# A change to a kernel

A Trainium2 kernel in raw Bass. Each change is traced through the code before it is run; then its result is given, and at the end why.

## The inputs

From the reference program:

~~~python
kernel_name = 'mk_lm_tower_d1_tok_ids768_r4_343781'
~~~

The reference program's inputs, by name, type and shape:

~~~text
x: int32 [8, 1024]
L0_tok_weight: float32 [50257, 192]
L0_attn_W_qkv: float32 [192, 576]
L0_attn_b_qkv: float32 [576]
L0_ffn_Wg: float32 [192, 8]
L0_ffn_W1: float32 [8, 192, 768]
L0_ffn_b1: float32 [8, 768]
L0_ffn_W2: float32 [8, 768, 192]
L0_ffn_b2: float32 [8, 192]
~~~

## The kernel

This version passes the check below. Parts that the changes do not touch are left out, as marked.

~~~python
from contextlib import ExitStack
import numpy as np
import concourse.bass as bass
from concourse import mybir
ALU = mybir.AluOpType
ACT = mybir.ActivationFunctionType
F32 = mybir.dt.float32
F16 = mybir.dt.float16
I32 = mybir.dt.int32
U32 = mybir.dt.uint32
AX = mybir.AxisListType
P = 128
ALPHA = 0.99
LN_EPS = 1e-5
WSCALE = 64.0
CH = 4
GT = CH * P
TM = 256
META = 8
NCONST = 688
C_ID, C_UP, C_MASK, C_ONE, C_EX, C_REG, C_TOK, C_TAB, C_PAD = 0, 128, 256, 384, 512, 520, 528, 592, 672
C_ROW, C_VAR, C_OUT, C_POW = 674, 675, 676, 678
# ... lines 23 to 41 left out
def lm_tower(nc, x, emb, w_qkv, b_qkv, wg, w1, b1, w2, b2, consts, out):
    B, S = x.shape
    T = B * S
    D = emb.shape[1]
    E = wg.shape[1]
    H = w1.shape[2]
    K = 2
    NCH = T // P
    D1 = D - P
    HM = H // P
    HB = HM // 2
    CAP = int(1.25 * T * K / E)
    NT = T * K // TM + E
    SURE = T * K // TM
    NTAB = NT + 2
    REGION = T + TM
    ROW = 2 * D + META
    MF = D
    W1C, W2C = 4 * H, 2 * HM * D
    A128 = float(np.float64(np.float32(ALPHA)) ** P)
    assert S == 2 * GT and D1 == 64 and B == E and SURE % 4 == 0 and NT % 2 == 0 and T + TM == out.shape[0]
    disp = nc.dram_tensor("disp", [E * REGION + TM, ROW // 2], I32, kind="Internal").ap()
    with ExitStack() as ctx:
        def sem(name):
            return ctx.enter_context(nc.semaphore(name))
        def sb(name, shape, dt):
            return ctx.enter_context(nc.sbuf_tensor(name, shape, dt))
        def psum(name, shape, dt):
            return ctx.enter_context(nc.psum_tensor(name, shape, dt))
# ... lines 71 to 125 left out
        qs, zs = qzs[:, 0:4, :], qzs[:, 4:8, :]
        pt = sb("pt", [P, CH, P], F32)
        ps = sb("ps", [P, 2, CH, P], F16)
        s32 = sb("s32", [P, 2, D], F32)
        ss = [sb(f"ss{c}", [P, 4, 2 * P], F16) for c in range(CH)]
        x2n = sb("x2n", [P, CH, D], F32)
        x2s = [sb(f"x2s{u}", [P, CH, ROW], F16) for u in range(2)]
        x2f = [x2s[u][:, :, :].rearrange("p c r -> p (c r)").bitcast(F32).rearrange("p (c r) -> p c r", c=CH) for u in range(2)]
        x2i = [x2s[u][:, :, :].rearrange("p c r -> p (c r)").bitcast(I32).rearrange("p (c r) -> p c r", c=CH) for u in range(2)]
        x2t = sb("x2t", [P, 3, GT], F16)
        lg = sb("lg", [P, CH, E], F32)
# ... lines 137 to 159 left out
        past = xn[1][:, :, :].rearrange("p a b -> p (a b)")[:, 0:NTAB * E].rearrange("p (a b) -> p a b", b=E)
        prod = x2n[:, :, :].rearrange("p a b -> p (a b)")[:, 0:NTAB * E].rearrange("p (a b) -> p a b", b=E)
        tab_e = sb("tab_e", [P, NTAB], F32)
        tab_ew = sb("tab_ew", [P, NTAB], F32)
# ... lines 164 to 238 left out
        s_qh_ok = sem("qh_ok")
        s_ql_ok = sem("ql_ok")
        s_p_full = sem("p_full")
        s_pt_ok = sem("pt_ok")
        s_ph_ok = sem("ph_ok")
        s_pl_ok = sem("pl_ok")
        s_s_full = sem("s_full")
# ... lines 246 to 250 left out
        s_a_full = sem("a_full")
        s_h2_ok = sem("h2_ok")
        s_bn2_ok = sem("bn2_ok")
        s_mv2_ok = sem("mv2_ok")
        s_rstd2_ok = sem("rstd2_ok")
        s_x2n_ok = sem("x2n_ok")
        s_x2h_ok = sem("x2h_ok")
        s_x2l_ok = sem("x2l_ok")
        s_tp2_full = sem("tp2_full")
        s_tp2_a = sem("tp2_a")
# ... lines 261 to 314 left out
        s_var2_ok = sem("var2_ok")
        s_shift_ok = sem("shift_ok")
        s_shift2_ok = sem("shift2_ok")
        h_ld = [ctx.enter_context(nc.semaphore(f"h_ld{w}")) for w in range(4)]
        out_st = [ctx.enter_context(nc.semaphore(f"out_st{w}")) for w in range(4)]
        slot_st = [ctx.enter_context(nc.semaphore(f"slot_st{u}")) for u in range(2)]
        row_ld = [ctx.enter_context(nc.semaphore(f"row_ld{u}")) for u in range(2)]
        out_add = ctx.enter_context(nc.semaphore("out_add"))
        pad_ld = ctx.enter_context(nc.semaphore("pad_ld"))
        PASSES = ((0, 0), (0, 2), (2, 0), (1, 1), (3, 1))
        PASSES6 = ((0, 0), (0, 2), (2, 0), (1, 1), (1, 3), (3, 1))
        def settle(eng):
            eng.sem_inc(s_settled, 1)
        block = ctx.enter_context(nc.Block())
        def ge(eng, semaphore, value):
            if isinstance(value, int) and value <= 0:
                return
            eng.wait_ge(semaphore, value)
        def pipeline(eng, step):
            step(0, -1, True, True, False, False, False)
            step(0, 0, True, True, True, False, False)
            step(0, 1, True, True, True, True, False)
            with eng.Fori(0, B // 2 - 1) as i:
                for c in range(2, 6):
                    step(i, c, True, True, True, True, True)
            step(0, 2 * B - 2, False, True, True, True, True)
            step(0, 2 * B - 1, False, False, True, True, True)
            step(0, 2 * B, False, False, False, True, True)
            step(0, 2 * B + 1, False, False, False, False, True)
        def over_tiles(eng, tile):
            with eng.Fori(0, SURE // 4) as i:
                for k in range(4):
                    tile(2 * i + k // 2, k % 2)
            with eng.Fori(0, (NT - SURE) // 2) as i:
                has_rows = eng.value_load(live_i[0:1, bass.ds(i, 1)], min_val=0, max_val=1)
                with eng.If(has_rows != 0):
                    for u in range(2):
                        tile(i + SURE // 2, u)
        ADD_FREE = 64
        FREE = 16
        @block.sync
        def _(sp):
            sp.dma_start(cst[:, :], consts).then_inc(s_c_ld, 16)
            sp.dma_start(x_rows[:, :], x.rearrange("b (r p) -> (b r) p", p=P)).then_inc(s_x_ld, 16)
            sp.dma_start(wst[:, 0, :], w_qkv[0:P, :]).then_inc(s_w_ld, 16)
            sp.dma_start(wst[0:D1, 1, :], w_qkv[P:D, :]).then_inc(s_w_ld, 16)
            sp.dma_start(wst[D1:P, 1, :], w_qkv[P:D, :]).then_inc(s_w_ld, 16)
            sp.dma_start(wlast[:, :], w_qkv[D - 1:D, :].to_broadcast([P, 3 * D])).then_inc(s_w_ld, 16)
            for w in range(4):
                sp.sem_inc(out_st[w], FREE)
            sp.wait_ge(s_w_sub, 2)
            for r in (D1 - 1, P - 1):
                sp.dma_start(wst[r:r + 1, 1, :], b_qkv.rearrange("(a n) -> a n", a=1)).then_inc(s_w_bias, 16)
            sp.dma_start(g_st[:, 0, :], wg[0:P, :]).then_inc(s_g_ld, 16)
            sp.dma_start(g_st[0:D1, 1, :], wg[P:D, :]).then_inc(s_g_ld, 16)
            sp.dma_start(g_st[D1:P, 1, :], wg[P:D, :]).then_inc(s_g_ld, 16)
            sp.dma_start(g_last[:, :], wg[D - 1:D, :].to_broadcast([P, E])).then_inc(s_g_ld, 16)
            sp.wait_ge(s_g_sub, 2)
            sp.wait_ge(s_g_z, 1)
            for r in (D1 - 1, P - 1):
                sp.dma_start(g_st[r:r + 1, 1, :], g_zero[0:1, :]).then_inc(s_g_bias, 16)
            for e in range(E):
                sp.dma_start(b2_s[:, e * D:(e + 1) * D], b2[e:e + 1, :].to_broadcast([P, D])).then_inc(s_b2_ld, 16)
            def step(i, n, fetch, rows, attend, route, late):
                g, u, b = 4 * i + n, n % 2, 2 * i + n // 2
                if attend and u == 0:
                    e = b
                    ge(sp, s_e_l1, 2 * e)
                    ge(sp, s_e_l2, e)
                    sp.dma_start(w1_st[:, 0, :], w1[bass.ds(e, 1), 0:P, :].rearrange("e p n -> (e p) n"))\
                        .then_inc(s_e_ld, 16)
                    sp.dma_start(w1_st[0:D1, 1, :], w1[bass.ds(e, 1), P:D, :].rearrange("e p n -> (e p) n"))\
                        .then_inc(s_e_ld, 16)
                    sp.dma_start(w1_st[D1:P, 1, :], w1[bass.ds(e, 1), P:D, :].rearrange("e p n -> (e p) n"))\
                        .then_inc(s_e_ld, 16)
                    sp.dma_start(w1_last[:, :], w1[bass.ds(e, 1), D - 1, :].to_broadcast([P, H])).then_inc(s_e_ld, 16)
                    sp.dma_start(w2_st[:, :].rearrange("p (m n) -> p m n", m=HM),
                                 w2[bass.ds(e, 1), :, :].rearrange("e (m p) n -> p (e m) n", p=P)).then_inc(s_e_ld, 16)
                    sp.wait_ge(s_e_sub, 2 * e + 2)
                    for r in (D1 - 1, P - 1):
                        sp.dma_start(w1_st[r:r + 1, 1, :], b1[bass.ds(e, 1), :]).then_inc(s_e_bias, 16)
                if attend:
                    sp.wait_ge(s_h2_ok, CH * g + CH)
                    sp.dma_start(out[bass.ds(g * GT, GT), :].rearrange("(c p) d -> p c d", p=P),
                                 hr[n % 4][:, :, :]).then_inc(out_st[n % 4], 16)
# ... lines 400 to 410 left out
            def load(i, u):
                sp.wait_ge(s_t_tp, 2 * i + u + 1)
                sp.wait_ge(s_t_w, 2 * i + u + 1)
                first = sp.value_load(tab_row_i[0:1, bass.ds(2 * i + u, 1)], min_val=0, max_val=E * REGION)
                sp.dma_start(xri[u], disp[bass.ds(first, TM), :].rearrange("(h p) c -> p h c", p=P))\
                    .then_inc(row_ld[u], 16)
# ... lines 417 to 432 left out
        def _(pool):
# ... lines 434 to 444 left out
            for q in range(ADD_FREE // 16):
                pool.dma_start(out[T + q * D1:T + (q + 1) * D1, :], out_zero[0:D1, 0, :]).then_inc(out_add, 16)
            def gather(i, n):
                g, u, w, before = 4 * i + n, n % 2, n % 4, i + n // 4
# ... lines 449 to 452 left out
                pool.wait_ge(s_idg_ok, g + 1)
                ge(pool, s_x2n_ok, CH * (g - 3))
                pool.wait_ge(out_st[w], 16 * before + FREE)
                settle(pool)
                for c in range(CH):
                    pool.indirect_dma_start(hr[w][:, c, :], None, emb[:, :],
                                            bass.IndirectOffsetOnAxis(ap=idg[u][:, c:c + 1], axis=0))\
                        .then_inc(h_ld[w], 16)
            def deviation(g, n):
                mv_ok, var_ok, rstd_ok, shift_ok = ((s_mv_ok, s_var_ok, s_rstd_ok, s_shift_ok),
                                                    (s_mv2_ok, s_var2_ok, s_rstd2_ok, s_shift2_ok))[n]
                pool.wait_ge(mv_ok, CH * g + CH)
                settle(pool)
                pool.tensor_scalar(var[n][:, :], mv[n][:, :, 1], LN_EPS, (var_scale, 1.0)[n], ALU.add, ALU.mult)\
                    .then_inc(var_ok, 1)
                pool.tensor_scalar(neg_mean[n][:, :], mv[n][:, :, 0], -1.0, None, ALU.mult).then_inc(var_ok, 1)
                pool.wait_ge(var_ok, 2 * g + 2)
                pool.tensor_tensor(rstd[n][:, :], var[n][:, :], minus_half, ALU.pow).then_inc(rstd_ok, 1)
                pool.wait_ge(rstd_ok, g + 1)
                pool.tensor_tensor(shift[n][:, :], neg_mean[n][:, :], rstd[n][:, :], ALU.mult).then_inc(shift_ok, 1)
            def low_rows(g, u):
                pool.wait_ge(s_xh_ok, g + 1)
                pool.tensor_tensor(xs[u][:, :, 2 * P:3 * P], xn[u][:, :, 0:P], xs[u][:, :, 0:P], ALU.subtract)\
                    .then_inc(s_xl_ok, 1)
                pool.tensor_tensor(xs[u][:, :, D:D + D1 - 1], xn[u][:, :, P:D - 1], xs[u][:, :, P:D - 1],
                                   ALU.subtract).then_inc(s_xl_ok, 1)
            def scatter(u, k):
                for c in range(CH):
                    pool.indirect_dma_start(disp[:, :], bass.IndirectOffsetOnAxis(ap=slot[u][:, k, c:c + 1], axis=0),
                                            x2i[u][:, c, :], None).then_inc(slot_st[u], 16)
            def step(i, n, fetch, rows, attend, route, late):
                g, u, b = 4 * i + n, n % 2, 2 * i + n // 2
                v = 1 - u
                if rows:
                    low_rows(g + 1, v)
                if route:
                    deviation(g - 1, 1)
                if fetch:
                    gather(i, n + 2)
                if late:
                    pool.wait_ge(s_x2l_ok, 2 * (g - 1))
                    pool.wait_ge(s_wt_ok, 5 * (g - 1))
                    pool.wait_ge(s_slot_ok, g - 1)
                    settle(pool)
                    scatter(u, 0)
                if fetch:
                    deviation(g + 2, 0)
                if late:
                    scatter(u, 1)
            pool.wait_ge(s_ids_ok, 1)
            gather(0, 0)
            deviation(0, 0)
            pipeline(pool, step)
            for w in range(4):
                pool.wait_ge(out_st[w], 8 * B + FREE)
            pool.wait_ge(s_m_ok, 1)
            def tile(i, u):
                j = 2 * i + u
                pool.wait_ge(s_t_osum, 2 * j + 4)
                pool.wait_ge(s_t_w, j + 3)
                settle(pool)
                for b in range(2):
                    pool.tensor_scalar(oy[u][:, b, :], osum[u][:, b, :], wfin[u][:, b:b + 1], None, ALU.mult)\
                        .then_inc(s_t_oy, 1)
                pool.wait_ge(s_t_oy, 2 * j + 6)
                pool.wait_ge(out_add, 32 * j + ADD_FREE)
                settle(pool)
                for b in range(2):
                    pool.indirect_dma_start(out[:, :], bass.IndirectOffsetOnAxis(ap=dest[u][:, b:b + 1], axis=0),
                                            oy[u][:, b, :], None, compute_op=ALU.add).then_inc(out_add, 16)
            over_tiles(pool, tile)
        @block.scalar
        def _(act):
            act.wait_ge(s_w_bias, 32)
            act.activation(v_s[:, 0:2, :], wst[:, :, 2 * D:3 * D], ACT.Copy, scale=WSCALE).then_inc(s_v_h, 1)
            act.wait_ge(s_w_a, 1)
            act.activation(a_s[:, 0:2, :], ps_q[:, :, 0:2 * P], ACT.Copy, scale=WSCALE / D ** 0.5).then_inc(s_w_ah, 1)
            act.wait_ge(s_g_bias, 32)
            act.activation(g_s[:, 0:2, :], g_st[:, :, :], ACT.Copy, scale=WSCALE).then_inc(s_g_h, 1)
            def step(i, n, fetch, rows, attend, route, late):
                g, u, b = 4 * i + n, n % 2, 2 * i + n // 2
                v = 1 - u
                states = list(range(4 * u, min(4 * u + 4, 7)))
                def state(k):
                    act.wait_ge(s_s32_ok, 7 * b + k + 1)
                    act.copy(ss[k % CH][:, 0:2, 0:D], s32[:, :, :]).then_inc(s_sh_ok, 1)
                def normalise(g, n, src, dst):
                    shift_ok, xn_ok = ((s_shift_ok, s_xn_ok), (s_shift2_ok, s_x2n_ok))[n]
                    act.wait_ge(shift_ok, g + 1)
                    for c in range(CH):
                        act.activation(dst[:, c, 0:D - 1], src[:, c, 0:D - 1], ACT.Identity, bias=shift[n][:, c:c + 1],
                                       scale=rstd[n][:, c:c + 1]).then_inc(xn_ok, 1)
                def high_sums(a):
                    act.wait_ge(s_z_done, CH * g + 2 * a + 2)
                    act.copy(zs[:, 0:2, 2 * a * P:2 * (a + 1) * P], ps_z[a]).then_inc(s_zh_ok, 1)
                if attend:
                    ge(act, s_z_done, CH * g)
                    for a in range(2):
                        act.wait_ge(s_q_full, 2 * g + a + 1)
                        act.activation(qs[:, a, :], ps_q[:, a, :], ACT.Copy, scale=1.0 / WSCALE).then_inc(s_qh_ok, 1)
                if rows:
                    ge(act, s_xl_ok, 2 * g)
                    normalise(g + 1, 0, hr[(n + 1) % 4], xn[v])
                    act.wait_ge(s_xn_ok, CH * g + 2 * CH)
                    ge(act, s_z_done, CH * g)
                    act.activation(xs[v][:, :, 0:D - 1], xn[v][:, :, 0:D - 1], ACT.Copy).then_inc(s_xh_ok, 1)
                if attend:
                    state(states[0])
                if late:
                    act.wait_ge(s_tp2_full, g - 1)
                    act.copy(x2t[:, :, :], ps_t[:, 0:3, :]).then_inc(s_tp2_a, 1)
                if attend:
                    for a in range(2):
                        act.wait_ge(s_pt_ok, 2 * g + a + 1)
                        act.copy(ps[:, 0, 2 * a:2 * a + 2, :], pt[:, 2 * a:2 * a + 2, :]).then_inc(s_ph_ok, 1)
                    state(states[1])
                    ge(act, s_a_full, 2 * g)
                    high_sums(0)
                    state(states[2])
                if rows:
                    act.wait_ge(s_tp_full, g + 2)
                    act.copy(xt[v][:, :, :], ps_t[:, 0:3, :]).then_inc(s_tp_a, 1)
                if late:
                    act.wait_ge(s_gap_ok, g - 1)
                    act.activation(egap[:, :], gap[:, :], ACT.Exp, scale=1.0 / WSCALE).then_inc(s_egap_ok, 1)
                if attend:
                    high_sums(1)
                if route:
                    ge(act, s_x2l_ok, 2 * (g - 1))
                    normalise(g - 1, 1, hr[(n - 1) % 4], x2n)
                    act.wait_ge(s_x2n_ok, CH * g)
                    act.wait_ge(slot_st[v], 16 * K * CH * (b - 1 + u) + FREE)
                    act.activation(x2s[v][:, :, 0:D - 1], x2n[:, :, 0:D - 1], ACT.Copy).then_inc(s_x2h_ok, 1)
                if attend:
                    for k in states[3:]:
                        state(k)
                if attend and u == 0:
                    act.wait_ge(s_e_bias, 32 * b + 32)
                    act.activation(w1_s[:, bass.ds(b * W1C, 2 * H)], w1_st[:, :, :].rearrange("p a n -> p (a n)"),
                                   ACT.Copy, scale=WSCALE).then_inc(s_e_h1, 1)
                    act.activation(w2_s[:, bass.ds(b * W2C, HM * D)], w2_st[:, :], ACT.Copy, scale=WSCALE)\
                        .then_inc(s_e_h2, 1)
            pipeline(act, step)
            def tile(i, u):
                j = 2 * i + u
                for m in range(HB):
                    act.wait_ge(s_t_h, HB * j + m + 1)
                    act.activation(h32[:, 2 * m:2 * m + 2, :].rearrange("p a b -> p (a b)"), ps_h[m], ACT.Gelu,
                                   scale=1.0 / WSCALE).then_inc(s_t_gelu, 1)
                    act.activation(hs[:, 0, 2 * m:2 * m + 2, :].rearrange("p a b -> p (a b)"), ps_h[m], ACT.Gelu,
                                   scale=1.0 / WSCALE).then_inc(s_t_hh, 1)
            act.wait_ge(s_m_ok, 1)
            over_tiles(act, tile)
        @block.vector
        def _(dve):
            dve.wait_ge(s_x_ld, 16)
            dve.tensor_copy(x_rowsf[:, :], x_rows[:, :]).then_inc(s_xf_ok, 1)
# ... lines 610 to 616 left out
            for u in range(2):
                for c in range(CH):
                    dve.tensor_copy(xn[u][:, c, D - 1:D], row_scale).then_inc(s_c_init, 1)
                dve.memset(x2s[u][:, :, D - 1:D], 1.0).then_inc(s_c_init, 1)
                dve.memset(x2s[u][:, :, 2 * P - 1:2 * P], 0.0).then_inc(s_c_init, 1)
            for c in range(CH):
                dve.memset(ss[c][:, :, :], 0.0).then_inc(s_c_init, 1)
            NINIT = 3 + 2 * (CH + 2) + CH
            dve.wait_ge(s_c_init, NINIT)
            for u in range(2):
                dve.tensor_copy(xs[u][:, :, D - 1:D], xn[u][:, :, D - 1:D]).then_inc(s_c_init, 1)
                dve.wait_ge(s_c_init, NINIT + 2 * u + 1)
                dve.tensor_tensor(xs[u][:, :, 2 * P - 1:2 * P], xn[u][:, :, D - 1:D], xs[u][:, :, D - 1:D], ALU.subtract)\
                    .then_inc(s_c_init, 1)
            dve.wait_ge(s_xtr_full, 1)
            dve.tensor_copy(ids[:, :], ps_g[:, 0:NCH]).then_inc(s_ids_ok, 1)
            dve.wait_ge(s_w_ld, 64)
            for b in range(2):
                dve.tensor_tensor(wst[:, b, :], wst[:, b, :], wlast[:, :], ALU.subtract).then_inc(s_w_sub, 1)
            dve.wait_ge(s_w_tr, 1)
            for t in range(2):
                for m in range(2):
                    r = (P, D1)[m]
                    dve.tensor_copy(wqk_t[0:r, t, m, 0:D], ps_q[0:r, t, m * 2 * P:m * 2 * P + D]).then_inc(s_w_trc, 1)
                    dve.tensor_copy(wqk_t[0:r, t, m, D:2 * P], ps_q[0:r, t, m * 2 * P + P:m * 2 * P + D])\
                        .then_inc(s_w_trc, 1)
            dve.wait_ge(s_v_h, 1)
            dve.scalar_tensor_tensor(v_s[:, 2:4, :], wst[:, :, 2 * D:3 * D], WSCALE, v_s[:, 0:2, :],
                                     ALU.mult, ALU.subtract).then_inc(s_v_l, 1)
            dve.wait_ge(s_w_ah, 1)
            dve.scalar_tensor_tensor(a_s[:, 2:4, :], ps_q[:, :, 0:2 * P], WSCALE / D ** 0.5, a_s[:, 0:2, :],
                                     ALU.mult, ALU.subtract).then_inc(s_w_al, 1)
            dve.wait_ge(s_g_ld, 64)
            for b in range(2):
                dve.tensor_tensor(g_st[:, b, :], g_st[:, b, :], g_last[:, :], ALU.subtract).then_inc(s_g_sub, 1)
            dve.wait_ge(s_g_h, 1)
            dve.scalar_tensor_tensor(g_s[:, 2:4, :], g_st[:, :, :], WSCALE, g_s[:, 0:2, :],
                                     ALU.mult, ALU.subtract).then_inc(s_g_l, 1)
            def statistics(g, n, src):
                bn_ok, mv_ok = ((s_bn_ok, s_mv_ok), (s_bn2_ok, s_mv2_ok))[n]
                for c in range(CH):
                    dve.bn_stats(st[n][:, c, :], src[:, c, :]).then_inc(bn_ok, 1)
                for c in range(CH):
                    dve.wait_ge(bn_ok, CH * g + c + 1)
                    settle(dve)
                    dve.bn_aggr(mv[n][:, c, :], st[n][:, c, :]).then_inc(mv_ok, 1)
            def experts(e, u, part):
                if u == 0:
                    if part < 2:
                        dve.wait_ge(s_e_ld, 80 * e + 80)
                        dve.tensor_tensor(w1_st[:, part, :], w1_st[:, part, :], w1_last[:, :], ALU.subtract)\
                            .then_inc(s_e_sub, 1)
                elif part < 2:
                    dve.wait_ge(s_e_h1, e + 1)
                    dve.scalar_tensor_tensor(w1_s[:, bass.ds(e * W1C + (2 + part) * H, H)], w1_st[:, part, :], WSCALE,
                                             w1_s[:, bass.ds(e * W1C + part * H, H)], ALU.mult, ALU.subtract)\
                        .then_inc(s_e_l1, 1)
                else:
                    dve.wait_ge(s_e_h2, e + 1)
                    dve.scalar_tensor_tensor(w2_s[:, bass.ds(e * W2C + HM * D, HM * D)], w2_st[:, :], WSCALE,
                                             w2_s[:, bass.ds(e * W2C, HM * D)], ALU.mult, ALU.subtract).then_inc(s_e_l2, 1)
            def state(b, k):
                dve.wait_ge(s_s_full, 7 * b + k + 1)
                ge(dve, s_sl_ok, 7 * b + k)
                if k == 0:
                    dve.tensor_copy(s32[:, :, :], ps_s[:, :, 0:D]).then_inc(s_s32_ok, 1)
                else:
                    dve.scalar_tensor_tensor(s32[:, :, :], s32[:, :, :], A128, ps_s[:, :, 0:D],
                                             ALU.mult, ALU.add).then_inc(s_s32_ok, 1)
            def low_state(b, k):
                dve.wait_ge(s_sh_ok, 7 * b + k + 1)
                dve.tensor_tensor(ss[k % CH][:, 2:4, 0:D], s32[:, :, :], ss[k % CH][:, 0:2, 0:D], ALU.subtract)\
                    .then_inc(s_sl_ok, 1)
            def best_two(g, u):
# ... lines 691 to 696 left out
                for c in range(CH):
                    dve.wait_ge(s_top_ok, CH * g + c + 1)
                    settle(dve)
                    dve.max_index(topi[:, c, :], top[:, c, :], lg[:, c, :]).then_inc(s_topi_ok, 1)
                dve.tensor_tensor(gap[:, :], top[:, :, 1], top[:, :, 0], ALU.subtract).then_inc(s_gap_ok, 1)
                dve.wait_ge(s_topi_ok, CH * g + CH)
                dve.tensor_copy(topf[:, :, :], topi[:, :, 0:2].rearrange("p c k -> p k c")).then_inc(s_topf_ok, 1)
# ... lines 704 to 721 left out
                dve.tensor_copy(x2f[u][:, :, MF + 1], prio[:, bass.ds(g * CH, CH)]).then_inc(s_wt_ok, 1)
                dve.tensor_tensor(x2f[u][:, :, MF + 2], egap[:, :], prio[:, bass.ds(g * CH, CH)], ALU.mult)\
                    .then_inc(s_wt_ok, 1)
                dve.tensor_copy(x2f[u][:, :, MF + 3], topf[:, 0, :]).then_inc(s_wt_ok, 1)
                dve.tensor_copy(x2i[u][:, :, MF], tok_i[:, bass.ds(g * CH, CH)]).then_inc(s_wt_ok, 1)
                dve.wait_ge(s_pl_full, g + 1)
                dve.tensor_tensor(place[:, :, :], ps_pl, cst[:, C_REG:C_REG + E].unsqueeze(1).to_broadcast([P, CH, E]),
                                  ALU.add).then_inc(s_place_ok, 1)
                dve.tensor_reduce(hotred[:, :], hot16[:, :, :].rearrange("p c e -> p e c"), AX.X, ALU.add)\
                    .then_inc(s_hred_ok, 1)
                dve.wait_ge(s_place_ok, g + 1)
                for k in range(K):
                    dve.tensor_tensor(placed[:, k, :, :], hot[:, k, :, :], place[:, :, :], ALU.mult)\
                        .then_inc(s_placed_ok, 1)
                dve.wait_ge(s_hred_ok, g + 1)
                dve.tensor_tensor(hotsum[:, :], hotsum[:, :], hotred[:, :], ALU.add).then_inc(s_hsum_ok, 1)
                dve.wait_ge(s_placed_ok, 2 * g + 2)
                dve.tensor_reduce(slotf[:, :, :], placed[:, :, :, :], AX.X, ALU.add).then_inc(s_slotf_ok, 1)
                dve.wait_ge(s_hsum_ok, g + 1)
                dve.tensor_copy(hotsum16[:, :], hotsum[:, :]).then_inc(s_hs16_ok, 1)
                dve.wait_ge(s_slotf_ok, g + 1)
                dve.tensor_copy(slot[u][:, :, :], slotf[:, :, :]).then_inc(s_slot_ok, 1)
            def step(i, n, fetch, rows, attend, route, late):
                g, u, b = 4 * i + n, n % 2, 2 * i + n // 2
                v = 1 - u
                def low_sums(a):
                    dve.wait_ge(s_zh_ok, 2 * g + a + 1)
                    dve.tensor_tensor(zs[:, 2:4, 2 * a * P:2 * (a + 1) * P], ps_z[a],
                                      zs[:, 0:2, 2 * a * P:2 * (a + 1) * P], ALU.subtract).then_inc(s_zl_ok, 1)
                def outputs(a):
                    dve.wait_ge(s_a_full, 2 * g + a + 1)
                    for c in range(2 * a, 2 * a + 2):
                        dve.scalar_tensor_tensor(hr[n % 4][:, c, :], ps_y[a][:, c % 2, 0:D], out_scale, hr[n % 4][:, c, :],
                                                 ALU.mult, ALU.add).then_inc(s_h2_ok, 1)
                if attend:
                    for a in range(2):
                        dve.wait_ge(s_qh_ok, 2 * g + a + 1)
                        dve.scalar_tensor_tensor(qs[:, 2 + a, :], ps_q[:, a, :], 1.0 / WSCALE, qs[:, a, :],
                                                 ALU.mult, ALU.subtract).then_inc(s_ql_ok, 1)
                    state(b, 4 * u)
                if route:
                    dve.wait_ge(s_h2_ok, CH * g)
                    statistics(g - 1, 1, hr[(n - 1) % 4])
                if attend:
                    for a in range(2):
                        dve.wait_ge(s_p_full, g + 1)
                        dve.tensor_tensor(pt[:, 2 * a:2 * a + 2, :], ps_p[:, 2 * a:2 * a + 2, :],
                                          tri.unsqueeze(1).to_broadcast([P, 2, P]), ALU.mult).then_inc(s_pt_ok, 1)
                    low_state(b, 4 * u)
                    for a in range(2):
                        dve.wait_ge(s_ph_ok, 2 * g + a + 1)
                        dve.tensor_tensor(ps[:, 1, 2 * a:2 * a + 2, :], pt[:, 2 * a:2 * a + 2, :],
                                          ps[:, 0, 2 * a:2 * a + 2, :], ALU.subtract).then_inc(s_pl_ok, 1)
                    state(b, 4 * u + 1)
                    experts(b, u, 0)
                    low_state(b, 4 * u + 1)
                if late:
                    best_two(g - 2, u)
                if attend:
                    low_sums(0)
                    state(b, 4 * u + 2)
                    experts(b, u, 1)
                    low_state(b, 4 * u + 2)
                    experts(b, u, 2)
                if late:
                    places(g - 2, u, b - 1)
                if attend:
                    low_sums(1)
                    if u == 0:
                        state(b, 3)
                if fetch:
                    dve.wait_ge(h_ld[(n + 2) % 4], 16 * CH * (i + (n + 2) // 4 + 1))
                    statistics(g + 2, 0, hr[(n + 2) % 4])
                if attend:
                    outputs(0)
                    if u == 0:
                        low_state(b, 3)
                    outputs(1)
                if route:
                    dve.wait_ge(s_x2h_ok, g)
                    dve.tensor_tensor(x2s[v][:, :, 2 * P:3 * P], x2n[:, :, 0:P], x2s[v][:, :, 0:P], ALU.subtract)\
                        .then_inc(s_x2l_ok, 1)
                    dve.tensor_tensor(x2s[v][:, :, D:D + D1 - 1], x2n[:, :, P:D - 1], x2s[v][:, :, P:D - 1],
                                      ALU.subtract).then_inc(s_x2l_ok, 1)
            dve.wait_ge(h_ld[0], 16 * CH)
            statistics(0, 0, hr[0])
            pipeline(dve, step)
            done = [0]
            def link(ins):
                done[0] += 1
                ins.then_inc(s_n_ok, 1)
                dve.wait_ge(s_n_ok, done[0])
            def by_tile(ap):
                return ap.unsqueeze(1).to_broadcast([P, NTAB, E])
            def by_expert(ap):
                return ap.unsqueeze(2).to_broadcast([P, NTAB, E])
            tab_n = cst[:, C_TAB:C_TAB + NTAB]
            dve.wait_ge(s_n_full, 1)
            link(dve.tensor_copy(cnt[:, :], ps_n))
            link(dve.tensor_tensor(padf[:, :], cnt[:, :], cst[:, C_REG:C_REG + E], ALU.add))
            dve.tensor_copy(pad_i[:, :], padf[:, :]).then_inc(s_pad_ok, 1)
            link(dve.memset(limit[:, :], 0.0))
            link(dve.memset(limit_tok[:, :], 0.0))
            link(dve.memset(tab[:, :, :], 0.0))
            link(dve.tensor_scalar(tiles_i[:, :], cnt[:, :], TM / 2 - 0.75, 1.0 / TM, ALU.add, ALU.mult))
            link(dve.tensor_copy(tiles_f[:, :], tiles_i[:, :]))
            link(dve.tensor_tensor_scan(ends[:, :], ones[:, 0:E], tiles_f[:, :], 0.0, ALU.mult, ALU.add))
            link(dve.tensor_tensor(past[:, :, :], by_expert(tab_n), by_tile(ends[:, :]), ALU.is_ge))
            link(dve.tensor_reduce(tab_e[:, :], past[:, :, :], AX.X, ALU.add))
            link(dve.tensor_tensor(prod[:, :, :], past[:, :, :], by_tile(tiles_f[:, :]), ALU.mult))
            link(dve.tensor_reduce(tab_start[:, :], prod[:, :, :], AX.X, ALU.add))
            link(dve.tensor_tensor(tab_off[:, :], tab_n, tab_start[:, :], ALU.subtract))
            link(dve.tensor_scalar(tab_row0[:, :], tab_e[:, :], float(E) - 0.5, float(TM), ALU.is_lt, ALU.mult))
            link(dve.tensor_tensor(tab_offv[:, :], tab_off[:, :], tab_row0[:, :], ALU.mult))
            link(dve.scalar_tensor_tensor(tab_row[:, :], tab_e[:, :], float(REGION), tab_offv[:, :], ALU.mult, ALU.add))
            link(dve.tensor_copy(tab_row_i[:, :], tab_row[:, :]))
            link(dve.tensor_scalar(tab_ew[:, :], tab_e[:, :], float(E - 1), None, ALU.min))
            link(dve.tensor_copy(tab_e_i[:, :], tab_ew[:, :]))
            link(dve.tensor_scalar(live[:, :], tab_e[:, SURE:NT].rearrange("p (t u) -> p t u", u=2)[:, :, 0],
                                   float(E) - 0.5, None, ALU.is_lt))
            link(dve.tensor_copy(live_i[:, :], live[:, :]))
            dve.sem_inc(s_m_ok, 1)
            link(dve.tensor_copy(tab[:, :, 0], tab_e[:, :]))
            link(dve.tensor_reduce(over[:, 0:1], cnt[:, :], AX.X, ALU.max))
            link(dve.tensor_scalar(over[:, 1:2], over[:, 0:1], float(CAP), None, ALU.is_gt))
            link(dve.tensor_copy(over_i[:, :], over[:, 1:2]))
# ... lines 848 to 851 left out
            with dve.If(too_many != 0):
                def by_chunk(ap):
                    return ap.unsqueeze(2).to_broadcast([P, E, NCH])
                n0 = [0]
                def order(ins):
                    n0[0] += 1
                    ins.then_inc(s_b_ok, 1)
                    dve.wait_ge(s_b_ok, n0[0])
# ... lines 860 to 864 left out
                NP = 24
                with dve.Fori(0, NP) as r:
                    STEPS = 7
# ... lines 868 to 891 left out
                NK = T.bit_length()
# ... lines 893 to 923 left out
            def rows_in(j):
                dve.wait_ge(s_t_tp, j + 3)
                dve.tensor_copy(xtt[:, :, :], tview).then_inc(s_t_x, 1)
            rows_in(0)
            def tile(i, u):
                j = 2 * i + u
                for m in range(HB):
                    dve.wait_ge(s_t_gelu, HB * j + m + 1)
                    dve.wait_ge(s_t_hh, HB * j + m + 1 + HB)
                    dve.tensor_tensor(hs[:, 1, 2 * m:2 * m + 2, :], h32[:, 2 * m:2 * m + 2, :],
                                      hs[:, 0, 2 * m:2 * m + 2, :], ALU.subtract).then_inc(s_t_hl, 1)
                    if m == 1:
                        rows_in(j + 1)
# ... lines 937 to 943 left out
                dve.tensor_copy(wk[:, 0, :], xru[u][:, :, MF]).then_inc(s_t_info, 1)
                dve.tensor_tensor(wk[:, 1, :], w0, w1_, ALU.subtract).then_inc(s_t_info, 1)
                dve.tensor_copy(dest[u][:, :], xru[u][:, :, MF]).then_inc(s_t_info, 1)
                dve.wait_ge(s_t_info, 9 * j + 3)
# ... lines 948 to 966 left out
        def _(pe):
# ... lines 968 to 970 left out
            def step(i, n, fetch, rows, attend, route, late):
                g, u, b = 4 * i + n, n % 2, 2 * i + n // 2
                v = 1 - u
                def turn(src, full):
                    for a in range(3):
                        for c in range(CH):
                            last = pe.transpose(ps_t[:, a, c * P:(c + 1) * P], src[:, c, a * P:(a + 1) * P], ident16[:, :])
                    last.then_inc(full, 1)
                def state(k):
                    c = k % CH
                    ge(pe, s_s32_ok, 7 * b + k)
                    for q, (l, r) in enumerate(((0, 0), (2, 0), (0, 1))):
                        lhs = xs[u][:, c, l * P:(l + 1) * P]
                        if r == 0:
                            pe.matmul(ps_s[:, 0, 0:D], lhs, xs[u][:, c, 0:D], start=(q == 0), stop=False)
                        else:
                            pe.matmul(ps_s[:, 0, 0:P], lhs, xs[u][:, c, 2 * P:3 * P], start=False, stop=False)
                            pe.matmul(ps_s[:, 0, P:D], lhs, xs[u][:, c, D:2 * P], start=False, stop=True)
                    lhs = xs[u][:, c, P:2 * P]
                    pe.matmul(ps_s[:, 1, 0:D], lhs, xs[u][:, c, 0:D], start=True, stop=False)
                    pe.matmul(ps_s[:, 1, 0:P], lhs, xs[u][:, c, 2 * P:3 * P], start=False, stop=False)
                    pe.matmul(ps_s[:, 1, P:D], lhs, xs[u][:, c, D:2 * P], start=False, stop=True).then_inc(s_s_full, 1)
                def products(c):
                    for n, (q, r) in enumerate(PASSES):
                        last = pe.matmul(ps_p[:, c, :], xt[u][:, r, c * P:(c + 1) * P], qs[:, q, c * P:(c + 1) * P],
                                         start=(n == 0), stop=(n == 4))
                    if c == CH - 1:
                        last.then_inc(s_p_full, 1)
                def sums(c):
                    k = 4 * u + c
                    ge(pe, s_pl_ok, 2 * g + c // 2 + 1)
                    if k > 0:
                        pe.wait_ge(s_sl_ok, 7 * b + k)
                    for a in range(2):
                        ops = [(xs[u][:, c, 0:P], ps[:, 0, c, :]), (xs[u][:, c, 2 * P:3 * P], ps[:, 0, c, :]),
                               (xs[u][:, c, 0:P], ps[:, 1, c, :])] if a == 0 else \
                              [(xs[u][:, c, P:2 * P], ps[:, 0, c, :]), (xs[u][:, c, P:2 * P], ps[:, 1, c, :])]
                        if k > 0:
                            ops += [(ss[(k - 1) % CH][:, l, a * P:(a + 1) * P], qs[:, q, c * P:(c + 1) * P])
                                    for l, q in PASSES6]
                        for n, (l, r) in enumerate(ops):
                            last = pe.matmul(ps_z[c // 2][:, a, (c % 2) * P:(c % 2 + 1) * P], l, r, start=(n == 0), stop=(n == len(ops) - 1))
                    last.then_inc(s_z_done, 1)
                def output(c):
                    if c % 2 == 0:
                        pe.wait_ge(s_zl_ok, 2 * g + c // 2 + 1)
                        ge(pe, s_h2_ok, CH * g)
                    for n, (w, z) in enumerate(PASSES6):
                        last = pe.matmul(ps_y[c // 2][:, c % 2, 0:D], zs[:, z, c * P:(c + 1) * P], v_s[:, w, :],
                                         start=(n == 0), stop=(n == 5))
                    if c % 2:
                        last.then_inc(s_a_full, 1)
                if attend:
                    pe.wait_ge(s_tp_a, g + 1)
                    ge(pe, s_zl_ok, 2 * g)
                    for a in range(2):
                        for n, (w, r) in enumerate(PASSES):
                            last = pe.matmul(ps_q[:, a, :], a_s[:, w, a * P:(a + 1) * P], xt[u][:, r, :],
                                             start=(n == 0), stop=(n == 4))
                        last.then_inc(s_q_full, 1)
                    state(4 * u)
                if late:
                    pe.wait_ge(s_x2l_ok, 2 * (g - 1))
                    turn(x2s[u], s_tp2_full)
                if attend:
                    pe.wait_ge(s_ql_ok, 2 * g + 2)
                    ge(pe, s_h2_ok, CH * g)
                    for c in range(CH):
                        products(c)
                    state(4 * u + 1)
                if late:
                    pe.wait_ge(s_tp2_a, g - 1)
                    for c in range(CH):
                        for k, (w, r) in enumerate(PASSES):
                            last = pe.matmul(ps_lg[:, c, :], x2t[:, r, c * P:(c + 1) * P], g_s[:, w, :],
                                             start=(k == 0), stop=(k == 4))
                    last.then_inc(s_lg_full, 1)
                if attend:
                    sums(0)
                    sums(1)
                if rows:
                    pe.wait_ge(s_xl_ok, 2 * g + 4)
                    turn(xs[v], s_tp_full)
                if attend:
                    state(4 * u + 2)
                if late:
                    pe.wait_ge(s_hot16_ok, 2 * (g - 1))
                    for c in range(CH):
                        ops = [(ones16[:, :], hotsum16[:, :])] + [(ones16[:, :], hot16[:, a, :]) for a in range(c)] + \
                              [(upper16[:, :], hot16[:, c, :])]
                        for k, (l, r) in enumerate(ops):
                            last = pe.matmul(ps_pl[:, c, :], l, r, start=(k == 0), stop=(k == len(ops) - 1))
                    last.then_inc(s_pl_full, 1)
                if attend:
                    sums(2)
                    sums(3)
                    if u == 0:
                        state(3)
                    output(0)
                    output(1)
                    output(2)
                    output(3)
            def attention_weights():
                pe.wait_ge(s_w_bias, 32)
                for t in range(2):
                    for m in range(2):
                        rm, c0 = (P, D1)[m], t * D + m * P
                        pe.transpose(ps_q[0:rm, t, m * 2 * P:m * 2 * P + P], wst[:, 0, c0:c0 + rm], ident)
                        last = pe.transpose(ps_q[0:rm, t, m * 2 * P + P:m * 2 * P + D], wst[0:D1, 1, c0:c0 + rm],
                                            ident[0:D1, 0:D1])
                last.then_inc(s_w_tr, 1)
                pe.wait_ge(s_w_trc, 8)
                for b in range(2):
                    pe.matmul(ps_q[:, b, 0:2 * P], wqk_t[:, 0, 0, b * P:(b + 1) * P], wqk_t[:, 1, 0, :],
                              start=True, stop=False)
                    last = pe.matmul(ps_q[:, b, 0:2 * P], wqk_t[0:D1, 0, 1, b * P:(b + 1) * P], wqk_t[0:D1, 1, 1, :],
                                     start=False, stop=True)
                last.then_inc(s_w_a, 1)
                pe.wait_ge(s_v_l, 1)
                pe.wait_ge(s_w_al, 1)
                pe.wait_ge(s_g_l, 1)
            attention_weights()
# ... lines 1093 to 1103 left out
            def turn(i, u):
                pe.wait_ge(row_ld[u], 16 * i + 16)
                for a in range(3):
                    for c in range(2):
                        last = pe.transpose(tview[:, a, c * P:(c + 1) * P], xrow[u][:, c, a * P:(a + 1) * P], ident16[:, :])
                last.then_inc(s_t_tp, 1)
# ... lines 1110 to 1141 left out
def kernel(x, L0_tok_weight, L0_attn_W_qkv, L0_attn_b_qkv, L0_ffn_Wg, L0_ffn_W1, L0_ffn_b1, L0_ffn_W2, L0_ffn_b2):
# ... lines 1143 to 1145 left out
    B, S = x.shape
    T, D, E = B * S, L0_tok_weight.shape[1], L0_ffn_Wg.shape[1]
    consts = constants(T, E, T + TM, T * 2 // TM + E + 2)
    arrays, args = {}, []
    for name, a in (("x", x), ("emb", L0_tok_weight), ("w_qkv", L0_attn_W_qkv), ("b_qkv", L0_attn_b_qkv),
# ... lines 1151 to 1154 left out
        args.append(nc.dram_tensor("in_" + name, a.shape, mybir.dt.from_np(a.dtype), kind="ExternalInput").ap())
    out = nc.dram_tensor("out_0", (T + TM, D), F32, kind="ExternalOutput").ap()
# ... lines 1157 to 1160 left out
~~~

## The check

Each version is built for the chip and then run in the instruction-level simulator with its race detector on. The run must end, and the outputs must be finite and agree with the reference within bounds. A version can fail by a data race, a semaphore race, a deadlock, NaN or inf, wrong values, a read of memory that it has not written, or a refusal by the build. The simulator fills memory that was never written with NaN and refuses most reads of bytes that still belong to an earlier tile.

## Change 1, to the kernel above

~~~diff
--- before.py
+++ after.py
@@ -495,6 +495,12 @@
                     pool.wait_ge(s_slot_ok, g - 1)
                     settle(pool)
                     scatter(u, 0)
+                if route:
+                    pool.wait_ge(s_x2h_ok, g)
+                    pool.tensor_tensor(x2s[v][:, :, 2 * P:3 * P], x2n[:, :, 0:P], x2s[v][:, :, 0:P], ALU.subtract)\
+                        .then_inc(s_x2l_ok, 1)
+                    pool.tensor_tensor(x2s[v][:, :, D:D + D1 - 1], x2n[:, :, P:D - 1], x2s[v][:, :, P:D - 1],
+                                       ALU.subtract).then_inc(s_x2l_ok, 1)
                 if fetch:
                     deviation(g + 2, 0)
                 if late:
@@ -550,21 +556,20 @@
                     for a in range(2):
                         act.wait_ge(s_q_full, 2 * g + a + 1)
                         act.activation(qs[:, a, :], ps_q[:, a, :], ACT.Copy, scale=1.0 / WSCALE).then_inc(s_qh_ok, 1)
+                    for a in range(2):
+                        act.wait_ge(s_pt_ok, 2 * g + a + 1)
+                        act.copy(ps[:, 0, 2 * a:2 * a + 2, :], pt[:, 2 * a:2 * a + 2, :]).then_inc(s_ph_ok, 1)
+                    state(states[0])
                 if rows:
                     ge(act, s_xl_ok, 2 * g)
                     normalise(g + 1, 0, hr[(n + 1) % 4], xn[v])
                     act.wait_ge(s_xn_ok, CH * g + 2 * CH)
                     ge(act, s_z_done, CH * g)
                     act.activation(xs[v][:, :, 0:D - 1], xn[v][:, :, 0:D - 1], ACT.Copy).then_inc(s_xh_ok, 1)
-                if attend:
-                    state(states[0])
                 if late:
                     act.wait_ge(s_tp2_full, g - 1)
                     act.copy(x2t[:, :, :], ps_t[:, 0:3, :]).then_inc(s_tp2_a, 1)
                 if attend:
-                    for a in range(2):
-                        act.wait_ge(s_pt_ok, 2 * g + a + 1)
-                        act.copy(ps[:, 0, 2 * a:2 * a + 2, :], pt[:, 2 * a:2 * a + 2, :]).then_inc(s_ph_ok, 1)
                     state(states[1])
                     ge(act, s_a_full, 2 * g)
                     high_sums(0)
@@ -761,17 +766,18 @@
                     state(b, 4 * u)
                 if route:
                     dve.wait_ge(s_h2_ok, CH * g)
+                    ge(dve, s_rstd2_ok, g - 1)
                     statistics(g - 1, 1, hr[(n - 1) % 4])
                 if attend:
                     for a in range(2):
                         dve.wait_ge(s_p_full, g + 1)
                         dve.tensor_tensor(pt[:, 2 * a:2 * a + 2, :], ps_p[:, 2 * a:2 * a + 2, :],
                                           tri.unsqueeze(1).to_broadcast([P, 2, P]), ALU.mult).then_inc(s_pt_ok, 1)
-                    low_state(b, 4 * u)
                     for a in range(2):
                         dve.wait_ge(s_ph_ok, 2 * g + a + 1)
                         dve.tensor_tensor(ps[:, 1, 2 * a:2 * a + 2, :], pt[:, 2 * a:2 * a + 2, :],
                                           ps[:, 0, 2 * a:2 * a + 2, :], ALU.subtract).then_inc(s_pl_ok, 1)
+                    low_state(b, 4 * u)
                     state(b, 4 * u + 1)
                     experts(b, u, 0)
                     low_state(b, 4 * u + 1)
@@ -797,12 +803,6 @@
                     if u == 0:
                         low_state(b, 3)
                     outputs(1)
-                if route:
-                    dve.wait_ge(s_x2h_ok, g)
-                    dve.tensor_tensor(x2s[v][:, :, 2 * P:3 * P], x2n[:, :, 0:P], x2s[v][:, :, 0:P], ALU.subtract)\
-                        .then_inc(s_x2l_ok, 1)
-                    dve.tensor_tensor(x2s[v][:, :, D:D + D1 - 1], x2n[:, :, P:D - 1], x2s[v][:, :, P:D - 1],
-                                      ALU.subtract).then_inc(s_x2l_ok, 1)
             dve.wait_ge(h_ld[0], 16 * CH)
             statistics(0, 0, hr[0])
             pipeline(dve, step)
@@ -1029,15 +1029,17 @@
                                              start=(n == 0), stop=(n == 4))
                         last.then_inc(s_q_full, 1)
                     state(4 * u)
-                if late:
-                    pe.wait_ge(s_x2l_ok, 2 * (g - 1))
-                    turn(x2s[u], s_tp2_full)
-                if attend:
                     pe.wait_ge(s_ql_ok, 2 * g + 2)
                     ge(pe, s_h2_ok, CH * g)
                     for c in range(CH):
                         products(c)
+                if late:
+                    pe.wait_ge(s_x2l_ok, 2 * (g - 1))
+                    turn(x2s[u], s_tp2_full)
+                if attend:
                     state(4 * u + 1)
+                    sums(0)
+                    sums(1)
                 if late:
                     pe.wait_ge(s_tp2_a, g - 1)
                     for c in range(CH):
@@ -1045,9 +1047,6 @@
                             last = pe.matmul(ps_lg[:, c, :], x2t[:, r, c * P:(c + 1) * P], g_s[:, w, :],
                                              start=(k == 0), stop=(k == 4))
                     last.then_inc(s_lg_full, 1)
-                if attend:
-                    sums(0)
-                    sums(1)
                 if rows:
                     pe.wait_ge(s_xl_ok, 2 * g + 4)
                     turn(xs[v], s_tp_full)
~~~

### Trace

1. The hunks, in order.
 - Pool `step`: adds the two low-half subtracts writing `x2s[v]` (columns 256:384 and 192:255), after `s_x2h_ok >= g`, incrementing `s_x2l_ok`. They sit between `scatter(u, 0)` and `deviation(g + 2, 0)`.
 - Scalar: the `ps[:, 0]` copies and `state(states[0])` move ahead of `rows`.
 - Vector: adds `ge(dve, s_rstd2_ok, g - 1)`; `low_state(b, 4 * u)` moves behind the `s_pl_ok` pair; the `x2s` subtracts and their `s_x2h_ok` wait go.
 - Tensor: `products` go before `turn(x2s[u], ...)`; `sums(0)` and `sums(1)` go before the `ps_lg` matmuls.

2. Are the new Pool operands legal? All are SBUF; `x2n` is F32 and `x2s` F16, the same mix as `low_rows`. Core k serves its own 16 partitions, so no cross-core read arises. Column 255 keeps its memset 0.0.

3. Are the Pool reads ready? Scalar increments `s_x2h_ok` after waiting `s_x2n_ok >= CH * g`, so both sources have landed. The old scatter from `x2s[v]` was covered by `slot_st[v]`, which Scalar waits on before that copy. The tensor engine's read of `x2s[v]` in step g-1 ended before `s_tp2_full`, on which Scalar also waited in step g-1.

4. Who now sees `s_x2l_ok`? Only Pool increments it, twice per route step. At g=1 it reaches 2; at g=2 Pool and the tensor engine ask for 2. At g=2B+1 they ask for 4B, supplied at g=2B. Scalar's `2 * (g - 1)` still guards the rewrite of `x2n`.

5. What did the removed Vector wait protect?
 - `mv[1]`: Pool reads it for `var` and `neg_mean`. The new `s_rstd2_ok >= g - 1` follows `pool.wait_ge(var_ok, 2 * g + 2)`, where both reads are complete. At g=1 it is skipped, and nothing came before.
 - `shift[1]`, `rstd[1]`: Pool rewrites them in step g, Scalar read them in step g-1. Pool itself waited `s_x2h_ok >= g - 1` in step g-1, which closes it.

6. Could `places` now overwrite `x2s[u]` metadata or `slot[u]` while the step g-2 scatter reads them? Scalar waited `slot_st[u]` in step g-1. With `attend`, Vector waits `s_ph_ok` in step g, which follows that on Scalar. In steps 2B and 2B+1 there is no attend; the tensor engine waits `s_x2l_ok >= 2 * (g - 1)`, hence Pool's wait on `s_x2h_ok`, before `s_lg_full`. The line waiting on `s_lg_full` lies in the omitted part of `best_two`; that part is not changed. The late `prod` write over `x2n` rests on the same chain.

7. Can Scalar's reorder hang at step g? `s_pt_ok` needs Vector's `state(b, 4u)`, the statistics (Pool's step g-1 deviation) and `s_p_full`. `products` needs `s_ql_ok >= 2 * g + 2` and old `s_h2_ok` only. Then Scalar gives `s_ph_ok` and `s_sh_ok`, so Vector's `low_state` proceeds. `rows` needs `s_shift_ok >= g + 2`, made in Pool's step g-1. No cycle.

8. Can the tensor engine's reorder hang? `turn(x2s[u])` needs Pool's step g-1 subtracts, which need Scalar's step g-1. `sums(1)` needs `s_sl_ok >= 7b + 4u + 1`, from `low_state(b, 4u)`, ahead of `best_two`. `s_lg_full` comes after, and Vector needs it only in `best_two`.

9. Pool at g: `s_x2h_ok >= g` needs `high_sums(1)`, hence `sums(3)`, `turn(xs[v])` and Pool's own earlier `low_rows`. `s_hot16_ok` comes from Vector. The gather is issued before this wait, so Vector's `h_ld` is served. `scatter(u, 1)` lands later, but is wanted only in step g+1. Closed.

10. Overwrites after the reorder: `ps[:, 0]` is guarded by `ge(act, s_z_done, CH * g)`; `ss[0]` was last read by sums of step g-1 or earlier, the same wait. `s32` stays guarded by `s_sl_ok`.

11. PSUM banks: allocations are left out. Before the change, `sums(0)`, `turn(xs[v])` and `state(4u+2)` followed the `ps_lg` matmuls with no wait for `best_two`. `turn` now follows them more closely but gains no new unordered pair. Sums beside Scalar's `ps_t` read pairs with an old overlap of the same type: `sums(2)` and `sums(3)` ran after `turn(xs[v])`. Aliasing between those banks cannot be read from the printed lines.

12. Weighing: no fault was found. The riskiest new access is the Pool write to `x2s[v]`, closed by `pool.wait_ge(s_x2h_ok, g)`; the dropped Vector ordering is restored by `s_rstd2_ok`. The forecast is a pass, with the hidden PSUM layout as the remaining doubt.

Verdict before the run: it passes the check (chance of passing: 84 in 100).

### Result

The version passed the check.

## Why change 1 passed

A near version failed with a data race:

~~~text
RaceCondition: Single-core race (core 0)
WRITE(mv1) without proper synchronization with prior op READ(mv1) which is Pool instruction #380, but this WRITE is only synchronized with Pool instructions through #375.
Prior Instruction I-1070 :  PL TensorScalarPtr out=[dt.float32@var1_set:[[4, 128], [1, 4]]] in=[dt.float32@mv1_set+1:[[8, 128], [2, 4]], 0.00001, 1] op0=AluOpType.add reverse0=False op1=AluOpType.mult reverse1=False apply_transpose=False is_tensor_scalar_addr=False is_scalar_tensor_tensor=False is_tensor_tensor_scan=False negate_second_output=False  update:S[var2_ok]++1
[cut]
~~~

From that version to this one:

~~~diff
--- before.py
+++ after.py
@@ -767,4 +767,5 @@
                 if route:
                     dve.wait_ge(s_h2_ok, CH * g)
+                    ge(dve, s_rstd2_ok, g - 1)
                     statistics(g - 1, 1, hr[(n - 1) % 4])
                 if attend:
~~~

The easiest place to break was `mv[1]`. In step g, `statistics(g - 1, 1, ...)` on Vector overwrites what Pool's `deviation(g - 2, 1)` read in step g-1. In the passing kernel, Vector's `dve.wait_ge(s_x2h_ok, g)` at the end of each route step ordered this, because Scalar had first waited on `shift_ok`. The change moves that wait to Pool.

The near version lacks only `ge(dve, s_rstd2_ok, g - 1)`. Its message names the WRITE of `mv1` against Pool #380, the `var1` tensor_scalar reading `mv1`, with Vector ordered only through #375. The new line closes this: the count reaches g-1 when `deviation(g - 2, 1)` writes `rstd`, after `pool.wait_ge(var_ok, 2 * g + 2)` has seen both `mv` reads complete.

In steps with `attend`, Vector's `s_qh_ok` wait already orders the pair through Scalar's previous step. The message gives no step, so the exposed one is likely g = 2B, where `route` is true and `attend` is false.

The deciding rule, that a write needs a semaphore path from another engine's earlier read, comes from the message. The Trainium skill's overview also calls the engines independent and synchronized only through semaphores.

The trace in hindsight. The forecast was right. Step 5 decided it: it asked what the removed Vector wait protected, named `mv[1]`, and closed it with `s_rstd2_ok >= g - 1`; the near version's message names the same buffer and the same kind of read. Step 6 rested on the left-out part of `best_two` for the wait on `s_lg_full`, and step 11 on PSUM allocations that are not printed. The pass settles both for the simulator only; no chip was run.

To carry over. When work and its wait move from one engine to another, list every buffer the old wait also ordered for the engine that loses it, and check the drain steps, where the attention waits that give a second path are absent.
